# A change to a kernel

A Trainium2 kernel in raw Bass. Each change is traced through the code before it is run; then its result is given, and at the end why.

## The inputs

The reference program's inputs, by name, type and shape:

~~~text
L0_attn_x: float32 [1, 2048, 128]
L0_attn_time_decay: float32 [128, 1]
L0_attn_time_first: float32 [128, 1]
L0_attn_time_mix: float32 [1, 1, 128]
L0_attn_Wk: float32 [128, 128]
L0_attn_Wv: float32 [128, 128]
L0_attn_Wr: float32 [128, 128]
L0_attn_Wo: float32 [128, 128]
L0_ffn_Wg: float32 [128, 8]
L0_ffn_bg: float32 [8]
L0_ffn_W1: float32 [8, 128, 512]
L0_ffn_b1: float32 [8, 512]
L0_ffn_W2: float32 [8, 512, 128]
L0_ffn_b2: float32 [8, 128]
L0_ffn_Ws1: float32 [1, 128, 512]
L0_ffn_bs1: float32 [1, 512]
L0_ffn_Ws2: float32 [1, 512, 128]
L0_ffn_bs2: float32 [1, 128]
L0_c: float32 [1, 128]
L0_wmod: float32 [128, 768]
L1_attn_Wq: float32 [128, 128]
L1_attn_bq: float32 [128]
L1_attn_Wk: float32 [128, 128]
L1_attn_bk: float32 [128]
L1_attn_Wv: float32 [128, 128]
L1_attn_bv: float32 [128]
L1_ffn_router_w: float32 [8, 128]
L1_ffn_wg: float32 [8, 128, 512]
L1_ffn_wu: float32 [8, 128, 512]
L1_ffn_wd: float32 [8, 512, 128]
L1_c: float32 [1, 128]
L1_wmod: float32 [128, 768]
~~~

## The kernel

This version passes the check below. Parts that the changes do not touch are left out, as marked.

~~~python
from contextlib import ExitStack, contextmanager
import concourse.bass as bass
from concourse import mybir
F32 = mybir.dt.float32
BF16 = mybir.dt.bfloat16
I32 = mybir.dt.int32
ALU = mybir.AluOpType
ACT = mybir.ActivationFunctionType
AX = mybir.AxisListType
D = 128
NT = 2048
TB = 512
NB = NT // TB
NTILE = NT // 128
E = 8
F = 512
FC = F // 128
H = 16
DK = D // H
# ... lines 20 to 33 left out
XW = 256
XT = 2 * NT // XW + E - 1
XB = 4
XG = 6
NCHUNK = 2 * XT
WX = F + FC * D + FC + D
TD, TF, TM, C0, C1, BQ, BK = range(7)
SA, CA, GA, SB, CB, GB = range(6)
class Shared:
# ... lines 43 to 52 stand in the diff
        last = dve.bn_aggr(S.moments[:, 4 * b + u, :], S.stats[:, 4 * b + u, :])
    last.then_inc(S.ln_moments, 1)
# ... lines 55 to 61 left out
def rows_normal(eng, S, k, b):
    eng.wait_ge(S.ln_root, NB * k + b + 1)
    for u in range(4):
        t = 4 * b + u
        last = eng.tensor_scalar(S.hn[:, t, :], S.x_tok[:, t, :], S.moments[:, t, 0:1], S.inv_sd[:, t:t + 1], ALU.subtract, ALU.mult)
    last.then_inc(S.hn_ready, 1)
def rows_turn(pe, S, k, b, bank):
    n = NB * k + b + 1
    pe.wait_ge(S.hn_ready, n)
    if n > 2:
        pe.wait_ge(S.h_ready, n - 2)
    for u in range(4):
        last = pe.transpose(bank[:, blk(u, 128)], S.hn[:, 4 * b + u, :], S.ident)
    last.then_inc(S.hn_turned, 1)
# ... lines 76 to 80 left out
    def link(ins):
        S.linked += 1
        ins.then_inc(S.link_sem, 1)
        eng.wait_ge(S.link_sem, S.linked)
    return link
def router_block(pe, S, logits_ps, router_w, k, b, done):
    pe.wait_ge(S.h_ready, NB * k + b + 1)
    for u in range(4):
        t = 4 * b + u
        last = pe.matmul(logits_ps[:, blk(t, E)], h_tile(S, k, t), router_w, start=True, stop=True)
    last.then_inc(done, 1)
def stage_mix(nc, S, A):
    with ExitStack() as ctx:
        sb = lambda n, s, d=F32: ctx.enter_context(nc.sbuf_tensor(n, s, d))
        ps = lambda n: ctx.enter_context(nc.psum_tensor(n, [128, TB], F32))
# ... lines 96 to 98 left out
        w_out = sb("w_out", [128, D])
        small = sb("small", [128, 16])
# ... lines 101 to 115 stand in the diff
        logits_ps, mod_ps = ps("logits0"), ps("mod_ps")
        decay, first, one_m_tm = small[:, 0:1], small[:, 1:2], small[:, 2:3]
        silu_c, c_exp = small[:, 4:6], small[:, 6:8]
        mods = S.mod[:, :].rearrange("p (l m) -> p l m", l=2)
        sem = S.sem
        w_in, wmix_in, c_exped, silu_done, mod_mm = sem("w_in"), sem("wmix_in"), sem("c_exped"), sem("silu_done"), sem("mod_mm")
# ... lines 122 to 128 stand in the diff
        def _(pool):
            pool.wait_ge(S.one_set, 1)
            for b in range(NB):
                rows_root(pool, S, 0, b)
            def bound_k(b):
                pool.wait_ge(k_copied, b + 1)
# ... lines 135 to 159 stand in the diff
            sp.dma_start(S.cols[:, :], A["cols"]).then_inc(S.cols_in, 16)
            sp.dma_start(S.x_tok[:, blk(0, 4), :], A["x_rows"][:, blk(0, 4), :]).then_inc(S.x_in[0], 16)
            sp.dma_start(wmod[:, 0, 0:2 * D], A["wmod"][:, 0, 0:2 * D]).then_inc(w_in, 16)
            sp.dma_start(S.consts[:, 0:128], A["consts"][:, 0:128]).then_inc(S.ident_in, 16)
            for b in range(1, NB):
                sp.dma_start(S.x_tok[:, blk(b, 4), :], A["x_rows"][:, blk(b, 4), :]).then_inc(S.x_in[b], 16)
# ... lines 166 to 168 left out
            sp.dma_start(S.wr0[:, :], A["wg0"]).then_inc(S.rest_in, 16)
# ... lines 170 to 175 stand in the diff
                             S.hn[:, blk(b, 4), :]).then_inc(S.h_stored, 16)
        @block.tensor
        def _(pe):
# ... lines 179 to 181 left out
            pe.wait_ge(w_in, 16)
# ... lines 183 to 188 left out
            def kvr(b):
                pe.wait_ge(S.h_ready, b + 1)
                for j, bank in enumerate((k_ps, v_ps, r_ps)):
                    if b:
                        pe.wait_ge((k_copied, kv_done, r_read)[j], b)
# ... lines 194 to 204 stand in the diff
            pe.wait_ge(S.rest_in, 64)
# ... lines 206 to 212 left out
            for n, j in enumerate((GA, GB, 6 + GB)):
                last = pe.matmul(mod_ps[:, 128 + 128 * n:256 + 128 * n], S.mod[:, j:j + 1].to_broadcast([128, 128]), S.ident,
                                 start=True, stop=True)
# ... lines 216 to 229 stand in the diff
            act.activation(c_exp, S.cols[:, C0:C1 + 1], ACT.Exp, scale=-1.0).then_inc(c_exped, 1)
            act.activation(first, S.cols[:, TF:TF + 1], ACT.Exp).then_inc(coef, 1)
            act.activation(decay, S.cols[:, TD:TD + 1], ACT.Exp).then_inc(coef, 1)
            act.wait_ge(coef, 2)
            act.activation(decay, decay, ACT.Exp, scale=-1.0).then_inc(coef, 1)
            act.wait_ge(S.one_set, 1)
# ... lines 236 to 266 stand in the diff
            dve.memset(sum_kv[:, 0:1], 0.0)
            dve.memset(sum_k[:, 0:1], 0.0)
            link(dve.memset(decay_row[:, :], 0.0))
# ... lines 270 to 274 left out
            dve.wait_ge(coef, 3)
            link(dve.tensor_scalar(decay_row[:, :], decay_row[:, :], decay, None, ALU.add))
            def stats(b):
# ... lines 278 to 308 left out
            def out_weights():
# ... lines 310 to 356 stand in the diff
def top2_vector(dve, S, link, R, layer):
    wide = lambda a: a.unsqueeze(2).to_broadcast([128, NTILE, E])
    rev = S.rev.unsqueeze(1).to_broadcast([128, NTILE, E])
# ... lines 360 to 365 left out
    def pick(src, top, hot):
# ... lines 367 to 375 left out
class Routing:
    def __init__(self, sb, k):
# ... lines 378 to 383 left out
        self.top1 = sb(f"rt{k}_top1", [128, NTILE])
        self.top2 = sb(f"rt{k}_top2", [128, NTILE])
def stage_gelu_moe(nc, S, A):
    with ExitStack() as ctx:
# ... lines 388 to 395 stand in the diff
        hit = sb("hit0", [128, 128])
# ... lines 397 to 408 left out
        chunk_f = sb("chunk_f0", [128, 2, NTILE])
        in_chunk = sb("in_chunk0", [128, 2, NTILE, NCHUNK])
        tagged = sb("tagged0", [128, 2, NTILE, 2, NCHUNK])
        row_f = sb("row_f0", [128, 2, NCHUNK])
        gates = sb("gates0", [128, NCHUNK])
        from_row = sb("from_row0", [128, NCHUNK], I32)
# ... lines 415 to 421 stand in the diff
        hid_sb = sb("hid_sb", [128, FC, TB])
        hid = [S.sd[:, blk(f)] for f in range(FC)] + [hid_sb[:, f, :] for f in range(FC)]
        in_part = S.y_tok
# ... lines 425 to 428 left out
        turn_ps, slot_ps = aside[:, 128:256], aside[:, 256:384]
        offset_ps, total_ps, start_ps, passed_ps = aside[:, 384:385], aside[:, 385:386], aside[:, 386:387], aside[:, 388:388 + XT + XB]
        map_ps = aside[:, 416:416 + 2 * NCHUNK]
        part_iota, chunk_iota = maps[:, 0:128], maps[:, 128:128 + NCHUNK]
# ... lines 433 to 469 stand in the diff
            def turn_sel():
                pe.wait_ge(sorted_0, 1)
                pe.transpose(turn_ps, R.gate[:, :, :].rearrange("p e c -> p (e c)"), S.ident).then_inc(turned_0, 1)
# ... lines 473 to 482 left out
            def turn_slots():
                pe.wait_ge(sorted_0, 2)
                pe.wait_ge(w_row_ready, 1)
                pe.transpose(slot_ps, rank[:, :], S.ident).then_inc(turned_0, 1)
# ... lines 487 to 492 stand in the diff
                if n == 3:
                    last.then_inc(mapped, 1)
            def hidden_shared(b, f):
# ... lines 496 to 498 left out
                pe.matmul(hid_ps[n % 4][:, :], ws[:, blk(f, 128)], h_block(S, 1, b), start=True, stop=True).then_inc(hid_ready, 1)
# ... lines 500 to 580 left out
        def _(act):
# ... lines 582 to 584 left out
            for n in range(NB * FC):
# ... lines 586 to 588 left out
                act.activation(hid[n % (2 * FC)], hid_ps[n % 4][:, :], ACT.Gelu,
                               bias=ws[:, F + FC * D + n % FC:F + FC * D + n % FC + 1]).then_inc(gelu_done, 1)
            act.wait_ge(shared_used, NB * 4)
            for t in range(XT):
# ... lines 593 to 595 left out
                for f in range(FC):
                    act.wait_ge(hid_ready, FC * (NB + t) + f + 1)
                    act.activation(hid[FC * p + f][:, 0:XW], hid_ps[f][:, 0:XW], ACT.Gelu,
                                   bias=w[:, F + FC * D + f:F + FC * D + f + 1]).then_inc(gelu_done, 1)
        @block.vector
        def _(dve):
# ... lines 602 to 636 left out
            link(dve.tensor_copy(chunk_f[:, :, :], slot_chunk[:, :, :]))
            def add_shared(b):
                dve.wait_ge(shared_used, 4 * (b + 1))
# ... lines 640 to 650 stand in the diff
                                      part_iota.unsqueeze(1).to_broadcast([128, 8, 128]), ALU.is_equal).then_inc(tags_ready, 1)
            add_shared(0)
            dve.wait_ge(mapped, 1)
            row_ps, gate_ps = map_ps[:, 0:NCHUNK], map_ps[:, NCHUNK:2 * NCHUNK]
# ... lines 655 to 669 left out
            def scale(t):
# ... lines 671 to 689 left out
        def _(pool):
# ... lines 691 to 699 left out
            def scatter(t):
                pool.wait_ge(y_scaled, t + 1)
# ... lines 702 to 707 stand in the diff
                gather(t)
            for t in range(XT):
                if t + XG - 1 < XT:
                    gather(t + XG - 1)
                scatter(t)
Q_PARTS = (0, 0, 0, 1, 1, 2)
K_PARTS = (0, 1, 2, 0, 1, 0)
KP = DK * len(Q_PARTS)
KM = KP + 3
VW = DK + 1
HEAD_B = 64
def stage_qkv(nc, S, A):
# ... lines 720 to 747 stand in the diff
                    sp.dma_start(A["qk_parts"][j].rearrange("s d h t -> (d h) s t")[:, :, blk(b)],
# ... lines 749 to 755 stand in the diff
                    n = 2 * b + j
                    if n >= 2:
                        pe.wait_ge(rest_done, n - 1)
                    pe.matmul(qk_ps[j][:, :], wqkv[:, j, :], h_block(S, 2, b), start=True, stop=True).then_inc(qk_mm, 1)
# ... lines 760 to 764 left out
            def place(b):
                for j in range(2):
                    pe.wait_ge(part3, 2 * b + j + 1)
                    for p in range(2):
                        n = 4 * b + 2 * j + p
                        if n >= 2:
                            pe.wait_ge(placed, n - 1)
                        for s in range(3):
                            last = pe.matmul(pick_ps[n % 2][0:HEAD_B + KP, :], pick[:, j, p, s, :], parts[:, b % 2, j, s, :],
                                             start=(s == 0), stop=(s == 2))
                        last.then_inc(picked, 1)
            def turn(b):
                rows_turn(pe, S, 2, b, turn_ps[b % 2])
            turn(0)
            turn(1)
# ... lines 780 to 786 stand in the diff
            place(1)
            project(3)
            place(2)
# ... lines 790 to 795 stand in the diff
                act.activation(h_block(S, 2, b), turn_ps[b % 2][:, :], ACT.Identity, bias=S.mod[:, 6 + SA:7 + SA],
                               scale=S.mod[:, 6 + CA:7 + CA]).then_inc(S.h_ready, 1)
            def place(b):
                for j, op in enumerate((S.qop, S.kop)):
                    for p in range(2):
                        n = 4 * b + 2 * j + p
                        act.wait_ge(picked, n + 1)
                        rows = slice(0, HEAD_B + KP)
                        if j == 0:
                            act.activation(op[rows, p, blk(b)], pick_ps[n % 2][rows, :], ACT.Copy).then_inc(placed, 1)
                        else:
                            act.activation(op[rows, p, blk(b)], pick_ps[n % 2][rows, :], ACT.Identity,
                                           bias=one_col[rows, :]).then_inc(placed, 1)
            def first_parts(b):
                for j in range(2):
# ... lines 811 to 815 left out
                    act.activation(parts[:, b % 2, j, 0, :], qk_ps[j][:, :], ACT.Identity,
                                   bias=S.cols[:, BQ + j:BQ + j + 1]).then_inc(part1, 1)
# ... lines 818 to 830 left out
            for b in range(2, NB):
                first_parts(b)
                second_parts(b)
                place(b - 1)
            place(NB - 1)
        @block.vector
# ... lines 837 to 843 stand in the diff
                link(dve.tensor_tensor(x, x, S.y_tok[0][:, blk(b, 4), :], ALU.add))
                dve.tensor_tensor(x, x, S.y_tok[1][:, blk(b, 4), :], ALU.add).then_inc(S.x_ready, 1)
                dve.wait_ge(S.x_ready, NB + b + 1)
                rows_stats(dve, S, 2, b)
            def split(b):
                for j in range(2):
                    n = 2 * b + j
                    dve.wait_ge(part1, n + 1)
                    dve.scalar_tensor_tensor(rest[:, b % 2, j, :], qk_ps[j][:, :], S.cols[:, BQ + j:BQ + j + 1], parts[:, b % 2, j, 0, :],
                                             ALU.add, ALU.subtract).then_inc(rest_done, 1)
# ... lines 854 to 858 left out
                for j in range(2):
                    n = 2 * b + j
                    dve.wait_ge(part2, n + 1)
                    dve.tensor_tensor(parts[:, b % 2, j, 2, :], rest[:, b % 2, j, :], parts[:, b % 2, j, 1, :],
                                      ALU.subtract).then_inc(part3, 1)
            add_rows(0)
            add_rows(1)
            rows_normal(dve, S, 2, 0)
# ... lines 867 to 876 stand in the diff
        def _(pool):
# ... lines 878 to 880 left out
NU = len(UNITS)
TURN_DELAY = 3
HALVES = 2
# ... lines 884 to 890 left out
FIRST_STEP = [min(s for s, x in enumerate(STEPS) if x[0] == u) for u in range(NU)]
LAST_STEP = [max(s for s, x in enumerate(STEPS) if x[0] == u) for u in range(NU)]
# ... lines 893 to 909 left out
def interleave():
    seen, mask, tail, move, round_trip = 0.06, 0.55, 0.17, 0.1, 6.0
    taken, drawn, given, used = [None] * NCH, [None] * (QUAD * NS), [None] * (2 * NS), [None] * (HALVES * NS)
    copied, rows, turned, parts = [None] * NU, [None] * NU, [None] * NU, [None] * NU
# ... lines 914 to 922 left out
    while n <= NCH or m < 2 * NS or h < HALVES * NS:
# ... lines 924 to 949 left out
        if h < HALVES * NS and drawn[QUAD * (h // HALVES) + 3] is not None:
            u = STEPS[h // HALVES][0]
            first = h // HALVES == FIRST_STEP[u] and u
# ... lines 953 to 955 left out
        if not now:
            pick = min(ready, key=lambda k: ready[k])
            pe = ready[pick]
        elif "turn" in now:
            pick = "turn"
        elif "products" in now and dve > pe + 1.2 and act > pe + 0.8:
            pick = "products"
        elif "chunk" in now and ("scores" not in now or dve <= act):
            pick = "chunk"
        else:
            pick = "scores" if "scores" in now else "products"
# ... lines 967 to 1006 left out
def stage_attention(nc, S, A):
    with ExitStack() as ctx:
        sb = lambda n, s, d=F32: ctx.enter_context(nc.sbuf_tensor(n, s, d))
        ps = lambda n, s: ctx.enter_context(nc.psum_tensor(n, s, F32))
# ... lines 1011 to 1017 stand in the diff
        max_parts = sb("max_parts", [128, 2, 2, 3, 2, 4], BF16)
        max_turned = sb("max_turned", [48, 2, 128], BF16)
        probs = sb("probs", [128, NPROBS, QUAD, TB])
# ... lines 1021 to 1030 stand in the diff
        turn_ready, turn_done, max_stored = sem("turn_ready"), sem("turn_done"), sem("max_stored")
        max_rows_in = [sem(f"max_rows_in{k}") for k in range(ROWS_AHEAD)]
# ... lines 1033 to 1035 left out
        divided, o_turned, logits_done = sem("divided"), sem("o_turned"), sem("logits1")
        block = ctx.enter_context(nc.Block())
# ... lines 1038 to 1046 stand in the diff
                sp.dma_start(A["max_rows"][u].rearrange("a s p (r q) -> (a s p r) q", q=128),
                             max_turned[:, u % 2, :]).then_inc(max_stored, 16)
# ... lines 1049 to 1057 left out
            def sums(u):
                g = UNITS[u][1]
                sp.wait_ge(o_out[0], 64 * (u // 2 + 1))
                sp.wait_ge(o_out[1], 64 * ((u + 1) // 2))
                sp.dma_start(num[:, blk(g)], A["attn_sums"][:, 0:DK, blk(g)]).then_inc(sums_in[g], 16)
                sp.dma_start(den[:, blk(g)], A["attn_sums"][:, DK:VW, blk(g)].to_broadcast([H, DK, TB])).then_inc(sums_in[g], 16)
            for kind, u in dma_order:
                if kind == 0:
                    max_rows(u)
                else:
# ... lines 1068 to 1070 left out
                    if u == 0:
                        sp.dma_start(A["slots"].bitcast(I32).rearrange("(e r) w -> r e w", e=E),
                                     A["empty_slots"].unsqueeze(1).to_broadcast([ST * 128, E, ROW])).then_inc(S.dram_init, 16)
                        sp.dma_start(A["y_sum"].bitcast(I32).rearrange("(c p) w -> p c w", p=128),
# ... lines 1075 to 1081 stand in the diff
            def rows_max(a):
                return slice(HEAD_B * a, HEAD_B * a + KM)
            loaded = set([0])
            def chunk(n):
# ... lines 1086 to 1092 left out
                bank = max_ps[n % 2]
# ... lines 1094 to 1141 left out
            def products(h):
                s, half = h // HALVES, h % HALVES
                u, kind, kt, off = STEPS[s]
                i, g = UNITS[u]
                first, end = s == FIRST_STEP[u], s == LAST_STEP[u]
                if half == 0:
                    if first and u:
                        pe.wait_ge(o_free, u)
                    pe.wait_ge(st_free, QUAD * (s + 1))
                if kind == "diag":
                    pieces = [(kt + r, 128 * r, 128 * (r + 1)) for r in (2 * half, 2 * half + 1)]
                else:
                    middle = (off + TB) // 2
                    pieces = [(kt, (off, middle)[half], (middle, TB)[half])]
                for k, (tile, start, stop) in enumerate(pieces):
                    for j in range(QUAD):
                        last = pe.matmul(o_ps[32 * j:32 * j + VW, start:stop], S.v_all[:, tile, QUAD * i + j, :],
                                         probs[:, s % NPROBS, j, start:stop], start=(first and half == 0 and k == 0),
                                         stop=(end and half == HALVES - 1))
                last.then_inc(probs_free, 1)
# ... lines 1162 to 1323 left out
def stage_swiglu_moe(nc, S, A):
    with ExitStack() as ctx:
        sb = lambda n, s, d=F32: ctx.enter_context(nc.sbuf_tensor(n, s, d))
        ps = lambda n: ctx.enter_context(nc.psum_tensor(n, [128, TB], F32))
        R = S.R1
        token_id = S.token_id
# ... lines 1330 to 1349 left out
        y_tok = sb("y_tok", [128, NTILE, D])
# ... lines 1351 to 1359 left out
        turn_ps = y_ps[1][:, 0:128]
# ... lines 1361 to 1363 left out
        sem = S.sem
# ... lines 1365 to 1594 left out
def build(nc, A):
    with ExitStack() as ctx:
        S = Shared()
        sb = lambda n, s, d=F32: ctx.enter_context(nc.sbuf_tensor(n, s, d))
        S.sem = lambda n: ctx.enter_context(nc.semaphore(n))
        S.x_tok = sb("x_tok", [128, NTILE, D])
        S.hn = sb("hn", [128, NTILE, D])
        S.hT = [sb(f"hT{n}", [128, NT + 1]) for n in range(2)]
        S.sd = sb("sd_s", [128, NT])
        S.xc = sb("xc_s", [128, NT])
        S.y_tok = [S.xc[:, :].rearrange("p (t d) -> p t d", d=D), sb("y_second", [128, NTILE, D])[:, :, :]]
        S.stats = sb("stats", [128, NTILE, 6])
# ... lines 1607 to 1613 stand in the diff
        S.cols = sb("cols_s", [128, 7])
        S.mod = sb("mod_s", [128, 12])
        S.mean_w = sb("mean_w", [128, 128])
        S.consts = sb("consts_s", [128, A["consts"].shape[1]])
        S.ident = S.consts[:, 0:128]
        S.same_expert = S.consts[:, 128:256]
        S.earlier_tile = S.consts[:, 256:384]
        S.rev = S.consts[:, 384:392]
        at = 393 + ROUNDS
        S.earlier_expert, S.tile_sizes = S.consts[:, at:at + 128], S.consts[:, at + 128:at + 128 + E]
        at += 128 + E
        S.tile_numbers, S.row_number = S.consts[:, at:at + XT + XB], S.consts[:, at + XT + XB:at + XT + XB + 1]
        S.last_expert_row = S.consts[:, at + XT + XB + 1:at + XT + XB + 2]
        S.bits = sb("bits", [128, (ROUNDS + 1) * NCAND], I32)
        S.cols_in, S.const_in, S.ident_in = S.sem("cols_in"), S.sem("const_in"), S.sem("ident_in")
        S.one_set, S.rest_in, S.h_stored = S.sem("one_set"), S.sem("rest_in"), S.sem("h_stored")
        S.to_exp, S.exped = S.sem("to_exp"), S.sem("exped")
        S.token_id = sb("token_id", [128, NTILE], I32)
        S.dram_init = S.sem("dram_init")
        S.link_sem, S.linked = S.sem("link"), 0
        S.y_in = [S.sem(f"y_in{b}") for b in range(NB)]
        S.x_ready, S.h_ready = S.sem("x_ready"), S.sem("h_ready")
        S.ln_stats, S.ln_moments, S.ln_eps, S.ln_root = S.sem("ln_stats"), S.sem("ln_moments"), S.sem("ln_eps"), S.sem("ln_root")
        S.hn_ready, S.hn_turned = S.sem("hn_ready"), S.sem("hn_turned")
        S.x_in = [S.sem(f"x_in{b}") for b in range(NB)]
        stage_mix(nc, S, A)
        S.kop = sb("kop", [128, NPAIR, NT], BF16)
        S.k_ones = S.sem("k_ones")
# ... lines 1642 to 1674 left out
    both = lambda n, m: np.concatenate([g[f"L0_ffn_{n}"], g[f"L0_ffn_{m}"]], axis=0)
# ... lines 1676 to 1683 left out
    maps = np.concatenate([wide(part), wide(np.arange(NCHUNK)), 1 + 2 * NT + part[:, None] + 128 * np.arange(NCHUNK)[None, :],
                           1 + row_of, 1 + NT + row_of], axis=1).astype(f32)
# ... lines 1686 to 1705 left out
    A = {n: nc.dram_tensor(f"in_{n}", a.shape, F32, kind="ExternalInput").ap() for n, a in arrays.items()}
# ... lines 1707 to 1714 left out
        A[n] = nc.dram_tensor(f"in_{n}", a.shape, I32, kind="ExternalInput").ap()
    later_query = np.where(part[None, :] < part[:, None], -BIG, 0.0)
    arrays["causal_t"] = cc(np.stack([np.tile(later_query[:, None, :], (1, 4, 1)), np.tile(np.eye(128)[:, None, :], (1, 4, 1))], axis=1)
                            .astype(ml_dtypes.bfloat16))
    A["causal_t"] = nc.dram_tensor("in_causal_t", (128, 2, 4, 128), BF16, kind="ExternalInput").ap()
    pick = np.zeros((128, 2, 2, 3, HEAD_B + KP), ml_dtypes.bfloat16)
    for j, rows in enumerate((Q_PARTS, K_PARTS)):
# ... lines 1722 to 1727 left out
    A["pick"] = nc.dram_tensor("in_pick", pick.shape, BF16, kind="ExternalInput").ap()
    arrays["one_col"] = cc(((part % HEAD_B >= KP) & (part % HEAD_B < KM)).astype(f32)[:, None])
    A["one_col"] = nc.dram_tensor("in_one_col", (128, 1), F32, kind="ExternalInput").ap()
    A["h_rows0"] = nc.dram_tensor("h_rows0", (NT, D), F32, kind="Internal").ap()
    A["y_two0"] = nc.dram_tensor("y_two0", (1 + 2 * NT + NCHUNK * 128, D), F32, kind="Internal").ap()
# ... lines 1733 to 1741 left out
~~~

## The check

Each version is built for the chip and then run in the instruction-level simulator with its race detector on. The run must end, and the outputs must be finite and agree with the reference within bounds. A version can fail by a data race, a semaphore race, a deadlock, NaN or inf, wrong values, a read of memory that it has not written, or a refusal by the build. The simulator fills memory that was never written with NaN and refuses most reads of bytes that still belong to an earlier tile.

## Change 1, to the kernel above

~~~diff
--- before.py
+++ after.py
@@ -43,10 +43,11 @@
     pass
 def blk(b, n=TB):
     return slice(b * n, (b + 1) * n)
-def rows_stats(dve, S, k, b):
+def rows_stats(dve, S, k, b, bank=None):
     n = NB * k + b + 1
     for u in range(4):
-        last = dve.bn_stats(S.stats[:, 4 * b + u, :], S.x_tok[:, 4 * b + u, :])
+        rows = S.x_tok[:, 4 * b + u, :] if bank is None else bank[:, blk(u, 128)]
+        last = dve.bn_stats(S.stats[:, 4 * b + u, :], rows)
     last.then_inc(S.ln_stats, 1)
     dve.wait_ge(S.ln_stats, n)
     for u in range(4):
@@ -101,15 +102,16 @@
         k_raw = sb("k_raw", [128, 2, TB])
         kf = sb("kf", [128, 2, TB])
         k_exp = sb("k_exp", [128, 2, TB])
-        r_exp = sb("r_exp", [128, 2, TB])
+        r_exp = sb("r_exp", [128, TB])
         kv = sb("kv", [128, 2, TB])
         r_plus_1 = sb("r_plus_1", [128, 2, TB])
         sum_kv = sb("sum_kv", [128, NT + 1])
         sum_k = sb("sum_k", [128, NT + 1])
         decay_row = sb("decay_row", [128, TB])
-        kv_first = sb("kv_first", [128, TB])
-        wkv = sb("wkv", [128, TB])
-        wk = sb("wk", [128, TB])
+        kv_first = sb("kv_first", [128, 2, TB])
+        k_first = sb("k_first", [128, 2, TB])
+        wkv = sb("wkv", [128, 2, TB])
+        wk = sb("wk", [128, 2, TB])
         rwkv = sb("rwkv", [128, 2, TB])
         turn_ps = [ps("turn0"), ps("turn1")]
         k_ps, v_ps, r_ps, o_ps = ps("k_ps"), ps("v_ps"), ps("r_ps"), ps("o_ps")
@@ -122,7 +124,8 @@
         coef, kvr_ready, k_copied, kmin_done = sem("coef"), sem("kvr_ready"), sem("k_copied"), sem("kmin_done")
         mods_done, w_ready = sem("mods_done"), sem("w_ready")
         kr_exped, kv_done, r_read, rwkv_ready, o_ready = sem("kr_exped"), sem("kv_done"), sem("r_read"), sem("rwkv_ready"), sem("o_ready")
-        scanned, kv_firsted, wkv_ready, r_plus = sem("scanned"), sem("kv_firsted"), sem("wkv_ready"), sem("r_plus")
+        scanned, summed, kv_firsted, wkv_ready, r_plus = sem("scanned"), sem("summed"), sem("kv_firsted"), sem("wkv_ready"), sem("r_plus")
+        k_firsted, wk_added, wk_ready, x_placed = sem("k_firsted"), sem("wk_added"), sem("wk_ready"), sem("x_placed")
         logits_done = sem("logits0")
         block = ctx.enter_context(nc.Block())
         @block.gpsimd
@@ -135,25 +138,33 @@
                 if b >= 2:
                     pool.wait_ge(kr_exped, b - 1)
                 pool.tensor_scalar(kf[:, b % 2, :], k_raw[:, b % 2, :], 60.0, None, ALU.min).then_inc(kmin_done, 1)
-            def weigh_first(b):
-                pool.wait_ge(kv_done, b + 1)
-                pool.tensor_scalar(kv_first[:, :], kv[:, b % 2, :], first, None, ALU.mult).then_inc(kv_firsted, 1)
+            def weigh(b):
+                pool.wait_ge(k_firsted, b + 1)
+                pool.wait_ge(summed, b + 1)
+                if b >= 2:
+                    pool.wait_ge(rwkv_ready, b - 1)
+                pool.tensor_tensor(wk[:, b % 2, :], k_first[:, b % 2, :], sum_k[:, blk(b)], ALU.add).then_inc(wk_added, 1)
+                pool.wait_ge(wk_added, b + 1)
+                pool.wait_ge(r_plus, b + 1)
+                pool.tensor_tensor(wk[:, b % 2, :], wk[:, b % 2, :], r_plus_1[:, b % 2, :], ALU.mult).then_inc(wk_ready, 1)
             def add_before(b):
                 pool.wait_ge(kv_firsted, b + 1)
                 pool.wait_ge(scanned, b + 1)
-                if b:
-                    pool.wait_ge(rwkv_ready, b)
-                pool.tensor_tensor(wkv[:, :], kv_first[:, :], sum_kv[:, blk(b)], ALU.add).then_inc(wkv_ready, 1)
-            pool.wait_ge(coef, 3)
+                if b >= 2:
+                    pool.wait_ge(rwkv_ready, b - 1)
+                pool.tensor_tensor(wkv[:, b % 2, :], kv_first[:, b % 2, :], sum_kv[:, blk(b)], ALU.add).then_inc(wkv_ready, 1)
             bound_k(0)
+            bound_k(1)
+            weigh(0)
+            add_before(0)
             for b in range(NB):
-                weigh_first(b)
+                if b + 2 < NB:
+                    bound_k(b + 2)
                 if b + 1 < NB:
-                    bound_k(b + 1)
-                add_before(b)
+                    weigh(b + 1)
+                    add_before(b + 1)
                 if b:
                     rows_root(pool, S, 1, b - 1)
-                    rows_normal(pool, S, 1, b - 1)
             rows_root(pool, S, 1, NB - 1)
         @block.sync
         def _(sp):
@@ -170,6 +181,16 @@
             sp.dma_start(S.bgB[:, :], A["bg0"].to_broadcast([128, E])).then_inc(S.rest_in, 16)
             sp.dma_start(S.consts[:, 128:], A["consts"][:, 128:]).then_inc(S.const_in, 16)
             sp.dma_start(S.bits[:, :], A["bits"]).then_inc(S.const_in, 16)
+            sp.dma_start(S.ws[:, :], A["wx0"][E * 128:(E + 1) * 128, :]).then_inc(S.ws_in, 16)
+            sp.dma_start(S.b2s[:, :, :], A["bs2"]).then_inc(S.ws_in, 16)
+            sp.dma_start(S.maps[:, :], A["maps0"]).then_inc(S.ws_in, 16)
+            sp.dma_start(S.wqkv[:, :, :], A["wqkv"]).then_inc(S.qkv_in, 16)
+            sp.dma_start(S.bvB[:, :], A["bv"].to_broadcast([128, D])).then_inc(S.qkv_in, 16)
+            sp.dma_start(S.pick[:, :, :, :, :], A["pick"]).then_inc(S.qkv_in, 16)
+            sp.dma_start(S.one_col[:, :], A["one_col"]).then_inc(S.qkv_in, 16)
+            sp.dma_start(S.causal_t[:, :, :, :], A["causal_t"]).then_inc(S.causal_in, 16)
+            sp.dma_start(S.wr1[:, :], A["wr1"]).then_inc(S.causal_in, 16)
+            sp.dma_start(S.token_id[:, :], A["token_id"]).then_inc(S.causal_in, 16)
             for b in range(NB):
                 sp.wait_ge(S.hn_ready, NB + b + 1)
                 sp.dma_start(A["h_rows0"].rearrange("(p t) d -> p t d", t=NTILE)[:, blk(b, 4), :],
@@ -194,11 +215,13 @@
                     pe.matmul(bank[:, :], w_now[:, j, :], h_block(S, 0, b), start=True, stop=False)
                     pe.matmul(bank[:, :], w_before[:, j, :], S.hT[0][:, blk(b)], start=False, stop=True).then_inc(kvr_ready, 1)
             def out(b):
-                pe.wait_ge(rwkv_ready, b + 1)
                 if b:
                     pe.wait_ge(S.x_ready, b)
+                    pe.wait_ge(S.ln_stats, NB + b)
+                pe.matmul(o_ps[:, :], S.ident, S.x_tok[:, blk(b, 4), :], start=True, stop=False)
+                pe.wait_ge(rwkv_ready, b + 1)
                 for u in range(4):
-                    last = pe.matmul(o_ps[:, blk(u, 128)], rwkv[:, b % 2, blk(u, 128)], w_out[:, :], start=True, stop=True)
+                    last = pe.matmul(o_ps[:, blk(u, 128)], rwkv[:, b % 2, blk(u, 128)], w_out[:, :], start=False, stop=(u == 3))
                 last.then_inc(o_ready, 1)
             pe.wait_ge(w_ready, 2)
             kvr(0)
@@ -216,14 +239,16 @@
             last.then_inc(mod_mm, 1)
             pe.wait_ge(w_ready, 3)
             for b in range(NB):
-                if b and b + 1 < NB:
-                    kvr(b + 1)
+                if b + 2 < NB:
+                    kvr(b + 2)
+                if b >= 2:
+                    rows_turn(pe, S, 1, b - 2, turn_ps[b % 2])
                 out(b)
-                if b:
-                    rows_turn(pe, S, 1, b - 1, turn_ps[(b - 1) % 2])
-                    router_block(pe, S, logits_ps, S.wr0[:, :], 1, b - 1, logits_done)
-            rows_turn(pe, S, 1, NB - 1, turn_ps[(NB - 1) % 2])
-            router_block(pe, S, logits_ps, S.wr0[:, :], 1, NB - 1, logits_done)
+                if b >= 2:
+                    router_block(pe, S, logits_ps, S.wr0[:, :], 1, b - 2, logits_done)
+            for b in (NB - 2, NB - 1):
+                rows_turn(pe, S, 1, b, turn_ps[b % 2])
+                router_block(pe, S, logits_ps, S.wr0[:, :], 1, b, logits_done)
         @block.scalar
         def _(act):
             act.wait_ge(S.cols_in, 16)
@@ -236,31 +261,68 @@
             def place(k, b, scale, shift):
                 act.wait_ge(S.hn_turned, NB * k + b + 1)
                 act.activation(h_block(S, k, b), turn_ps[b % 2][:, :], ACT.Identity, bias=shift, scale=scale).then_inc(S.h_ready, 1)
-            def exponents(b):
+            def copy_k(b):
                 act.wait_ge(kvr_ready, 3 * b + 1)
                 if b >= 2:
-                    act.wait_ge(rwkv_ready, b - 1)
+                    act.wait_ge(kmin_done, b - 1)
                 act.activation(k_raw[:, b % 2, :], k_ps[:, :], ACT.Copy).then_inc(k_copied, 1)
+            def exp_k(b):
+                act.wait_ge(kmin_done, b + 1)
+                if b >= 2:
+                    act.wait_ge(summed, b - 1)
+                    act.wait_ge(kv_done, b - 1)
+                    act.wait_ge(wk_ready, b - 1)
+                act.activation(k_exp[:, b % 2, :], kf[:, b % 2, :], ACT.Exp).then_inc(kr_exped, 1)
+                act.wait_ge(kr_exped, b + 1)
+                act.activation(k_first[:, b % 2, :], k_exp[:, b % 2, :], ACT.Identity, bias=S.tiny[:, :], scale=first).then_inc(k_firsted, 1)
+            def exp_r(b):
                 act.wait_ge(kvr_ready, 3 * b + 3)
-                act.activation(r_exp[:, b % 2, :], r_ps[:, :], ACT.Exp, scale=-1.0).then_inc(r_read, 1)
+                if b:
+                    act.wait_ge(r_plus, b)
+                act.activation(r_exp[:, :], r_ps[:, :], ACT.Exp, scale=-1.0).then_inc(r_read, 1)
                 act.wait_ge(r_read, b + 1)
-                act.activation(r_plus_1[:, b % 2, :], r_exp[:, b % 2, :], ACT.Identity, bias=S.one[:, :]).then_inc(r_plus, 1)
-                act.wait_ge(kmin_done, b + 1)
-                act.activation(k_exp[:, b % 2, :], kf[:, b % 2, :], ACT.Exp).then_inc(kr_exped, 1)
+                if b >= 2:
+                    act.wait_ge(wk_ready, b - 1)
+                act.activation(r_plus_1[:, b % 2, :], r_exp[:, :], ACT.Identity, bias=S.one[:, :]).then_inc(r_plus, 1)
+            def weigh_first(b):
+                act.wait_ge(kv_done, b + 1)
+                if b >= 2:
+                    act.wait_ge(wkv_ready, b - 1)
+                act.activation(kv_first[:, b % 2, :], kv[:, b % 2, :], ACT.Identity, bias=S.zero[:, :], scale=first).then_inc(kv_firsted, 1)
+            def keep_x(b):
+                act.wait_ge(o_ready, b + 1)
+                act.activation(S.x_tok[:, blk(b, 4), :], o_ps[:, :].rearrange("p (t d) -> p t d", d=D), ACT.Copy).then_inc(S.x_ready, 1)
             act.wait_ge(mods_done, 2)
             for b in range(NB):
                 place(0, b, S.mod[:, CA:CA + 1], S.mod[:, SA:SA + 1])
-            exponents(0)
-            exponents(1)
+            act.wait_ge(coef, 3)
+            copy_k(0)
+            exp_k(0)
+            exp_r(0)
+            copy_k(1)
+            weigh_first(0)
+            exp_k(1)
+            exp_r(1)
             act.wait_ge(mods_done, 3)
             for b in range(NB):
+                if b + 1 < NB:
+                    weigh_first(b + 1)
                 if b + 2 < NB:
-                    exponents(b + 2)
+                    copy_k(b + 2)
+                if b >= 2:
+                    place(1, b - 2, S.mod[:, CB:CB + 1], S.mod[:, SB:SB + 1])
+                if b + 2 < NB:
+                    exp_k(b + 2)
+                    exp_r(b + 2)
+                keep_x(b)
+            for b in (NB - 2, NB - 1):
                 place(1, b, S.mod[:, CB:CB + 1], S.mod[:, SB:SB + 1])
         @block.vector
         def _(dve):
             link = make_link(dve, S)
             dve.memset(S.minus_half[:, :], -0.5)
+            dve.memset(S.zero[:, :], 0.0)
+            dve.memset(S.tiny[:, :], 1e-9)
             dve.memset(S.one[:, :], 1.0).then_inc(S.one_set, 1)
             dve.memset(S.mean_w[:, :], 1.0 / D)
             dve.memset(S.hT[0][:, 0:1], 0.0)
@@ -310,47 +372,49 @@
                 dve.wait_ge(mod_mm, 3)
                 link(dve.tensor_copy(S.gate_rows[:, :, :], mod_ps[:, 128:512].rearrange("p (g d) -> p g d", g=3)))
                 dve.tensor_tensor(w_out[:, :], wmix[:, 3, :], S.gate_rows[:, 0, :], ALU.mult).then_inc(w_ready, 1)
-            def products(b):
+            def sums(b):
+                new = slice(1 + b * TB, 1 + (b + 1) * TB)
                 dve.wait_ge(kr_exped, b + 1)
+                if b:
+                    dve.wait_ge(summed, b)
+                    dve.wait_ge(scanned, b)
+                dve.tensor_tensor_scan(sum_k[:, new], decay_row[:, :], k_exp[:, b % 2, :], sum_k[:, b * TB:b * TB + 1],
+                                       ALU.mult, ALU.add).then_inc(summed, 1)
                 dve.wait_ge(kvr_ready, 3 * b + 2)
+                if b >= 2:
+                    dve.wait_ge(kv_firsted, b - 1)
                 dve.tensor_tensor(kv[:, b % 2, :], k_exp[:, b % 2, :], v_ps[:, :], ALU.mult).then_inc(kv_done, 1)
                 dve.wait_ge(kv_done, b + 1)
-            def scans(b):
-                new = slice(1 + b * TB, 1 + (b + 1) * TB)
-                if b:
-                    dve.wait_ge(scanned, b)
                 dve.tensor_tensor_scan(sum_kv[:, new], decay_row[:, :], kv[:, b % 2, :], sum_kv[:, b * TB:b * TB + 1],
                                        ALU.mult, ALU.add).then_inc(scanned, 1)
-                link(dve.tensor_tensor_scan(sum_k[:, new], decay_row[:, :], k_exp[:, b % 2, :], sum_k[:, b * TB:b * TB + 1],
-                                            ALU.mult, ALU.add))
             def quotient(b):
-                link(dve.scalar_tensor_tensor(wk[:, :], k_exp[:, b % 2, :], first, sum_k[:, blk(b)], ALU.mult, ALU.add))
-                dve.wait_ge(r_plus, b + 1)
-                link(dve.scalar_tensor_tensor(wk[:, :], wk[:, :], 1e-9, r_plus_1[:, b % 2, :], ALU.add, ALU.mult))
-                link(dve.reciprocal(wk[:, :], wk[:, :]))
+                dve.wait_ge(wk_ready, b + 1)
+                link(dve.reciprocal(wk[:, b % 2, :], wk[:, b % 2, :]))
                 dve.wait_ge(wkv_ready, b + 1)
                 if b >= 2:
                     dve.wait_ge(o_ready, b - 1)
-                dve.tensor_tensor(rwkv[:, b % 2, :], wkv[:, :], wk[:, :], ALU.mult).then_inc(rwkv_ready, 1)
-                dve.wait_ge(rwkv_ready, b + 1)
-            def add_to_x(b):
+                dve.tensor_tensor(rwkv[:, b % 2, :], wkv[:, b % 2, :], wk[:, b % 2, :], ALU.mult).then_inc(rwkv_ready, 1)
+            def stats_again(b):
                 dve.wait_ge(o_ready, b + 1)
-                x = S.x_tok[:, blk(b, 4), :]
-                dve.tensor_tensor(x, x, o_ps[:, :].rearrange("p (t d) -> p t d", d=D), ALU.add).then_inc(S.x_ready, 1)
+                rows_stats(dve, S, 1, b, o_ps)
+            def normal_again(b):
                 dve.wait_ge(S.x_ready, b + 1)
-                rows_stats(dve, S, 1, b)
-            products(0)
-            scans(0)
+                rows_normal(dve, S, 1, b)
+            sums(0)
             modulations()
-            quotient(0)
+            sums(1)
             out_weights()
-            for b in range(1, NB):
-                products(b)
-                scans(b)
-                add_to_x(b - 1)
+            for b in range(NB):
+                if b and b + 1 < NB:
+                    sums(b + 1)
+                if b >= 2:
+                    normal_again(b - 2)
                 quotient(b)
-            add_to_x(NB - 1)
-            rows_normal(dve, S, 1, NB - 1)
+                if b:
+                    stats_again(b - 1)
+            normal_again(NB - 2)
+            stats_again(NB - 1)
+            normal_again(NB - 1)
             dve.wait_ge(logits_done, NB)
             link(dve.tensor_tensor(S.R0.p[:, :, :], logits_ps[:, 0:128].rearrange("p (t e) -> p t e", e=E),
                                    S.bgB[:, :].unsqueeze(1).to_broadcast([128, NTILE, E]), ALU.add))
@@ -388,8 +452,7 @@
         sb = lambda n, s, d=F32: ctx.enter_context(nc.sbuf_tensor(n, s, d))
         ps = lambda n: ctx.enter_context(nc.psum_tensor(n, [128, TB], F32))
         R = S.R0
-        maps = sb("maps0", [128, 128 + 2 * NCHUNK + 2 * NTILE])
-        b2s = sb("b2s", [1, 4, D])
+        maps, b2s, ws = S.maps, S.b2s, S.ws
         b2g = sb("b2g", [1, 4, D])
         one_row = sb("one_row", [1, 128])
         w2g = sb("w2g", [128, FC, D])
@@ -415,7 +478,6 @@
         to_row = sb("to_row0", [128, NCHUNK], I32)
         x_rows = sb("x_rows0", [128, XG, 2, D])
         x_slots = sb("x_slots0", [128, 3, XW])
-        ws = sb("w_shared", [128, WX])
         wx = [sb(f"wx_{p}", [128, WX]) for p in range(XB)]
         y_tmp = sb("y_tmp", [128, 2, D])
         y_rows = sb("y_rows0", [128, 3, 2, D])
@@ -433,37 +495,28 @@
         spare_row = maps[:, 128 + NCHUNK:128 + 2 * NCHUNK]
         row_tag = maps[:, 128 + 2 * NCHUNK:].rearrange("p (k t) -> p k t", k=2)
         sem = S.sem
-        ws_in, ws_gated = sem("ws_in"), sem("ws_gated")
+        ws_in, ws_gated = S.ws_in, sem("ws_gated")
         sorted_0, turned_0 = sem("sorted0"), sem("turned0")
         counted, totalled = sem("counted0"), sem("totalled0")
         w_row_ready = sem("w_row")
         tags_ready, mapped, rows_ready = sem("tags0"), sem("mapped0"), sem("rows_ready0")
+        in_chunk_ready, tagged_1 = sem("in_chunk_ready"), sem("tagged_1")
         wx_in = [sem(f"wx_in{p}") for p in range(XB)]
         x_in = [sem(f"x_in0_{p}") for p in range(XG)]
         x_turned, x_copied = sem("x_turned0"), sem("x_copied0")
         hid_ready, gelu_done = sem("hid_ready0"), sem("gelu0")
         shared_used, shared_read = sem("shared_used"), sem("shared_read")
         y_ready, y_based, y_scaled = sem("y_ready0"), sem("y_based0"), sem("y_scaled0")
-        y_out = [sem(f"y_out0_{p}") for p in range(3)]
+        y_out = S.y_out
         block = ctx.enter_context(nc.Block())
         @block.sync
         def _(sp):
-            sp.dma_start(ws[:, :], A["wx0"][E * 128:(E + 1) * 128, :]).then_inc(ws_in, 16)
-            sp.dma_start(b2s[:, :, :], A["bs2"]).then_inc(ws_in, 16)
-            sp.dma_start(maps[:, :], A["maps0"]).then_inc(ws_in, 16)
             sp.wait_ge(w_row_ready, 1)
             for t in range(XT):
                 if t >= XB:
                     sp.wait_ge(y_scaled, t - XB + 1)
                 row = sp.value_load(w_row[0:1, t:t + 1], min_val=0, max_val=(E - 1) * 128)
                 sp.dma_start(wx[t % XB][:, :], A["wx0"][bass.ds(row, 128), :]).then_inc(wx_in[t % XB], 16)
-            for p in range(3):
-                sp.wait_ge(y_out[p], 32 * len(range(p, XT, 3)))
-            for b in range(NB):
-                for k in range(2):
-                    sp.dma_start(S.y_tok[k][:, blk(b, 4), :],
-                                 A["y_two0"][1 + k * NT:1 + (k + 1) * NT, :].rearrange("(p t) d -> p t d", t=NTILE)[:, blk(b, 4), :]
-                                 ).then_inc(S.y_in[b], 16)
         @block.tensor
         def _(pe):
             pe.wait_ge(S.const_in, 32)
@@ -487,6 +540,8 @@
             def maps_of(n):
                 k, half = n // 2, n % 2
                 pe.wait_ge(tags_ready, n + 1)
+                if k:
+                    pe.wait_ge(tagged_1, 2)
                 for t in range(8 * half, 8 * half + 8):
                     last = pe.matmul(map_ps, in_part[k][:, t, :], tagged[:, k, t, :, :].rearrange("p a c -> p (a c)"),
                                      start=(n == 0 and t == 0), stop=(n == 3 and t == NTILE - 1))
@@ -640,11 +695,13 @@
                 x = S.x_tok[:, blk(b, 4), :]
                 dve.tensor_tensor(x, x, shared_ps[b % 3][:, :].rearrange("p (t d) -> p t d", d=D), ALU.add).then_inc(shared_read, 1)
             wide_c = lambda a, n: a.unsqueeze(2).to_broadcast([128, n, NCHUNK])
-            for k, top in enumerate((R.top1, R.top2)):
-                link(dve.tensor_tensor(in_chunk[:, k, :, :], wide_c(chunk_f[:, k, :], NTILE),
-                                       chunk_iota.unsqueeze(1).to_broadcast([128, NTILE, NCHUNK]), ALU.is_equal))
-                for c, tag in enumerate((row_tag[:, k, :], top[:, :])):
-                    link(dve.tensor_tensor(tagged[:, k, :, c, :], in_chunk[:, k, :, :], wide_c(tag, NTILE), ALU.mult))
+            for k in range(2):
+                dve.tensor_tensor(in_chunk[:, k, :, :], wide_c(chunk_f[:, k, :], NTILE),
+                                  chunk_iota.unsqueeze(1).to_broadcast([128, NTILE, NCHUNK]), ALU.is_equal).then_inc(in_chunk_ready, 1)
+            dve.wait_ge(in_chunk_ready, 2)
+            for c, tag in enumerate((row_tag[:, 0, :], R.top1[:, :])):
+                link(dve.tensor_tensor(tagged[:, 0, :, c, :], in_chunk[:, 0, :, :], wide_c(tag, NTILE), ALU.mult))
+            for k in range(2):
                 for half in range(2):
                     ts = slice(8 * half, 8 * half + 8)
                     dve.tensor_tensor(in_part[k][:, ts, :], part_f[:, k, ts].unsqueeze(2).to_broadcast([128, 8, 128]),
@@ -702,6 +759,10 @@
                 for c in range(2):
                     pool.indirect_dma_start(A["y_two0"], bass.IndirectOffsetOnAxis(to_row[:, 2 * t + c:2 * t + c + 1], 0),
                                             y_rows[:, t % 3, c, :], None).then_inc(y_out[t % 3], 16)
+            pool.wait_ge(in_chunk_ready, 2)
+            for c, tag in enumerate((row_tag[:, 1, :], R.top2[:, :])):
+                pool.tensor_tensor(tagged[:, 1, :, c, :], in_chunk[:, 1, :, :], tag.unsqueeze(2).to_broadcast([128, NTILE, NCHUNK]),
+                                   ALU.mult).then_inc(tagged_1, 1)
             pool.wait_ge(S.h_stored, 16 * NB)
             pool.wait_ge(rows_ready, 3)
             for t in range(XG - 1):
@@ -720,28 +781,29 @@
     with ExitStack() as ctx:
         sb = lambda n, s, d=F32: ctx.enter_context(nc.sbuf_tensor(n, s, d))
         ps = lambda n: ctx.enter_context(nc.psum_tensor(n, [128, TB], F32))
-        wqkv = sb("wqkv", [128, 3, D])
-        bvB = sb("bvB", [128, D])
+        wqkv, bvB, pick, one_col = S.wqkv, S.bvB, S.pick, S.one_col
         rest = sb("qk_rest", [128, 2, 2, TB])
         parts = sb("parts_sb", [128, 2, 2, 3, TB], BF16)
-        pick = sb("pick", [128, 2, 2, 3, HEAD_B + KP], BF16)
-        one_col = sb("one_col", [128, 1])
         turn_ps = [ps("turn3a"), ps("turn3b")]
         qk_ps = [ps("qk0"), ps("qk1")]
         v_ps = [ps("v0"), ps("v1")]
         pick_ps = [ps("pick0"), ps("pick1")]
         sem = S.sem
-        w_in, qk_mm, part1, rest_done, part2, part3 = (
-            sem("w_in3"), sem("qk_mm"), sem("part1"), sem("rest_done"), sem("part2"), sem("part3"))
-        pick_in, picked, placed = sem("pick_in"), sem("picked"), sem("placed")
+        qk_mm, part1, rest_done, part2, part3 = (
+            sem("qk_mm"), sem("part1"), sem("rest_done"), sem("part2"), sem("part3"))
+        picked, placed = sem("picked"), sem("placed")
         v_mm, v_done = sem("v_mm"), sem("v_done")
         block = ctx.enter_context(nc.Block())
+        def load_y(eng, k):
+            for p in range(3):
+                eng.wait_ge(S.y_out[p], 32 * len(range(p, XT, 3)))
+            for b in range(NB):
+                eng.dma_start(S.y_tok[k][:, blk(b, 4), :],
+                              A["y_two0"][1 + k * NT:1 + (k + 1) * NT, :].rearrange("(p t) d -> p t d", t=NTILE)[:, blk(b, 4), :]
+                              ).then_inc(S.y_in[b], 16)
         @block.sync
         def _(sp):
-            sp.dma_start(wqkv[:, :, :], A["wqkv"]).then_inc(w_in, 16)
-            sp.dma_start(bvB[:, :], A["bv"].to_broadcast([128, D])).then_inc(w_in, 16)
-            sp.dma_start(pick[:, :, :, :, :], A["pick"]).then_inc(pick_in, 16)
-            sp.dma_start(one_col[:, :], A["one_col"]).then_inc(pick_in, 16)
+            load_y(sp, 0)
             for b in range(NB):
                 for j in range(2):
                     sp.wait_ge(part3, 2 * b + j + 1)
@@ -749,7 +811,7 @@
                                  parts[:, b % 2, j, :, :]).then_inc(S.parts_out[b % 2], 16)
         @block.tensor
         def _(pe):
-            pe.wait_ge(w_in, 32)
+            pe.wait_ge(S.qkv_in, 64)
             def project(b):
                 pe.wait_ge(S.h_ready, 2 * NB + b + 1)
                 for j in range(2):
@@ -780,7 +842,6 @@
             project(0)
             turn(2)
             project(1)
-            pe.wait_ge(pick_in, 32)
             turn(3)
             place(0)
             project(2)
@@ -790,6 +851,7 @@
             place(3)
         @block.scalar
         def _(act):
+            load_y(act, 1)
             act.wait_ge(S.k_ones, NQ)
             def shift(b):
                 act.wait_ge(S.hn_turned, 2 * NB + b + 1)
@@ -837,7 +899,7 @@
         def _(dve):
             link = make_link(dve, S)
             dve.memset(S.v_all[:, :, :, DK:VW], 1.0)
-            dve.wait_ge(w_in, 32)
+            dve.wait_ge(S.qkv_in, 64)
             def add_rows(b):
                 dve.wait_ge(S.y_in[b], 32)
                 x = S.x_tok[:, blk(b, 4), :]
@@ -867,10 +929,10 @@
             add_rows(2)
             rows_normal(dve, S, 2, 1)
             add_rows(3)
+            rows_normal(dve, S, 2, 2)
             split(0)
-            rows_normal(dve, S, 2, 2)
+            rows_normal(dve, S, 2, 3)
             split(1)
-            rows_normal(dve, S, 2, 3)
             split(2)
             split(3)
         @block.gpsimd
@@ -1011,7 +1073,7 @@
         num, den = S.sd, S.hT[0]
         o_sb = S.xc[:, 0:2 * TB].rearrange("p (a t) -> p a t", a=2)
         chunk_max = sb("chunk_max", [128, 2, 4, NB + 1, 2, 2])
-        causal_t = sb("causal_t", [128, 2, 4, 128], BF16)
+        causal_t, wr1 = S.causal_t, S.wr1
         later, same = causal_t[:, 0, :, :], causal_t[:, 1, :, :]
         neg_max = sb("neg_max", [128, 2, 4, 2, 2])
         max_rest = sb("max_rest", [128, 4, 2, 2])
@@ -1021,10 +1083,9 @@
         max_ps = [ps(f"max{n}", [128, 2, TB]) for n in range(2)]
         st_ps = [ps(f"st{n}", [128, TB]) for n in range(3)]
         o_ps = ps("o_acc", [128, TB])
-        wr1 = sb("wr1", [128, E])
         o_turn_ps, h_turn_ps, logits_ps = max_ps[0][:, 0, :], max_ps[0][:, 1, :], max_ps[1][:, 0, 0:128]
         sem = S.sem
-        causal_in, o_zeroed = sem("causal_in"), sem("o_zeroed")
+        o_zeroed = sem("o_zeroed")
         ops_in = [None] + [sem(f"ops_in{i}") for i in range(1, NQ)]
         scores_ready, chunk_done = sem("scores_ready"), sem("chunk_done")
         neg_max_ready, split, parts_ready = sem("neg_max"), sem("max_split"), sem("max_parts")
@@ -1038,9 +1099,6 @@
         slots, dma_order, late = interleave()
         @block.sync
         def _(sp):
-            sp.dma_start(causal_t[:, :, :, :], A["causal_t"]).then_inc(causal_in, 16)
-            sp.dma_start(wr1[:, :], A["wr1"]).then_inc(causal_in, 16)
-            sp.dma_start(S.token_id[:, :], A["token_id"]).then_inc(causal_in, 16)
             def max_rows(u):
                 i, g = UNITS[u]
                 sp.wait_ge(turn_done, u + 1)
@@ -1075,7 +1133,7 @@
                                      A["empty_slots"][0:128, 0:D].unsqueeze(1).to_broadcast([128, NTILE + ST, D])).then_inc(S.dram_init, 16)
         @block.tensor
         def _(pe):
-            pe.wait_ge(causal_in, 48)
+            pe.wait_ge(S.causal_in, 48)
             pe.wait_ge(o_zeroed, 3)
             def rows(a):
                 return slice(HEAD_B * a, HEAD_B * a + KP)
@@ -1607,7 +1665,16 @@
         S.moments = sb("moments", [128, NTILE, 2])
         S.inv_sd = sb("inv_sd", [128, NTILE])
         S.minus_half = sb("minus_half", [128, 4])
-        S.one = sb("one", [128, 1])
+        S.one, S.zero, S.tiny = sb("one", [128, 1]), sb("zero", [128, 1]), sb("tiny", [128, 1])
+        S.ws, S.b2s = sb("w_shared", [128, WX]), sb("b2s", [1, 4, D])
+        S.maps = sb("maps0", [128, 128 + 2 * NCHUNK + 2 * NTILE])
+        S.wqkv, S.bvB = sb("wqkv", [128, 3, D]), sb("bvB", [128, D])
+        S.pick = sb("pick", [128, 2, 2, 3, HEAD_B + KP], BF16)
+        S.one_col = sb("one_col", [128, 1])
+        S.causal_t = sb("causal_t", [128, 2, 4, 128], BF16)
+        S.wr1 = sb("wr1", [128, E])
+        S.ws_in, S.qkv_in, S.causal_in = S.sem("ws_in"), S.sem("qkv_in"), S.sem("causal_in")
+        S.y_out = [S.sem(f"y_out0_{p}") for p in range(3)]
         S.gate_rows = sb("gate_rows", [128, 3, D])
         S.wr0, S.bgB = sb("wg0", [128, E]), sb("bgB", [128, E])
         S.R0, S.R1 = Routing(sb, 0), Routing(sb, 1)
~~~

### Trace

1. Hunks in diff order.
- `rows_stats` gains `bank`.
- Mix buffers: `r_exp` becomes single. `kv_first`, `k_first`, `wkv`, `wk` are two deep.
- New semaphores: `summed`, `k_firsted`, `wk_added`, `wk_ready`, `x_placed`.
- Pool: `weigh`, `add_before`, new order.
- SP: ten later-stage loads move into mix.
- PE: `out` adds x through `S.ident` into `o_ps`. `kvr` and the turns are reordered.
- ACT: split exponent helpers, `weigh_first`, `keep_x`, `S.zero` and `S.tiny`.
- DVE: `sums`, `quotient`, `stats_again`, `normal_again`.
- Gelu stage: shared weights become S members, `tagged[:, 1]` moves to Pool, the y loads leave.
- QKV: `load_y` on SP and ACT, `qkv_in` at 64, splits reordered.
- Attention: `causal_t`, `wr1`, `causal_in` become S members. Build: the new allocations.

2. `out(b)` arithmetic. The identity product `start=True` on all 512 columns of `o_ps` yields x. The four products `start=False` then cover columns 0-127 to 384-511. Does any slice overwrite? The first product set the bits of all 512 columns, and the Trainium skill's PSUM page says a later matmul adds where the bit is set. x + out results, as in the old add. Output is one 2 KiB bank. The moving view has 4 x 128 = 512 elements against 512 columns. Whether the builder wants identical ranks is not printed.

3. Reuse of `o_ps`. Readers are ACT `keep_x(b)` (`S.x_ready`) and DVE `stats_again(b)` (`S.ln_stats`). `out(1)` waits `x_ready >= 1` and `ln_stats >= 5`; `out(3)` waits 3 and 7. `ln_stats` holds 4 from the first norm, and each block adds one. Both readers are covered before the identity product overwrites.

4. Are the two readers ordered with each other? Both wait only for `o_ready >= b + 1`. Neither waits for the other before its PSUM read, so `keep_x(0)` and `bn_stats` for block 0 can overlap on one bank. The same skill page calls even ACT and DVE reads of one bank and quadrant together a collision on silicon. The bytes are only read, so an address-based race detector has no conflicting pair. Whether the simulator models a read-read collision cannot be settled from the lines. This stays open as the main risk.

5. x writes. `keep_x(b)` overwrites the x block after `o_ready`, which follows the PE identity read. The first norm's readers finished before `h_ready`, on which `kvr` depends. `normal_again(b)` waits `x_ready >= b+1` and, inside `rows_normal`, `ln_root >= 5+b`. Closed.

6. Double buffers, trip b=2 (slot 0).
- `k_raw`: `kmin_done >= 1`. `kf`: `kr_exped >= 1`.
- `k_exp`: `summed >= 1`, `kv_done >= 1`, `wk_ready >= 1`. The last implies `k_firsted >= 1`, so ACT's own read is past too, and it also frees `k_first`.
- `r_exp`: `r_plus >= 2`. `r_plus_1`: `wk_ready >= 1`.
- `kv`: `kv_firsted >= 1`, and `scanned >= 2` covers the scan.
- `kv_first`: `wkv_ready >= 1`. `wk` and `wkv`: `rwkv_ready >= 1`. `rwkv`: `o_ready >= 1`.
All slots are guarded; b=3 repeats with slot 1.

7. Same-engine reads after writes. Pool waits `wk_added >= b+1` between its add and multiply, ACT waits `kr_exped >= b+1` and `r_read >= b+1`, and DVE waits `kv_done >= b+1` and links the reciprocal. Scan carries: `summed >= b`, `scanned >= b`. `S.tiny` and `S.zero` are set before the `S.one` memset that increments `one_set`, and ACT waits for that; VectorE is strict FIFO by the skill.

8. Formula. Old: (k_exp*first + sum_k + 1e-9) * r_plus_1. New: `k_first` is k_exp*first + 1e-9, then + sum_k, then times r_plus_1. Only rounding differs. `sum_k[:, blk(b)]` needs column b*512, written by block b-1 or the memset.

9. Deadlock, start. ACT `copy_k(0)`, `exp_k(0)`, `exp_r(0)`, `copy_k(1)`: Pool's `bound_k(1)` needs `k_copied >= 2`, which ACT gives without `weigh`. DVE `sums(0)` gives `kv_done` 1 for `weigh_first(0)`. `sums(1)` needs `kr_exped` 2 and `kvr_ready` 5. The old loop started its calls at `kvr(2)`, so `kvr(1)` lies in the omitted lines before it, and the GA product comes after those. `out_weights` then gives `w_ready` 3.

10. Loop b=0. PE `kvr(2)` needs `k_copied`, `kv_done`, `r_read` of 2, all earlier. Pool `bound_k(2)` follows ACT `copy_k(2)`; `exp_k(2)` needs `wk_ready` 1 from the earlier `weigh(0)`. `quotient(0)` frees `out(0)`, and `keep_x(0)` follows.
b=1: `kvr(3)` needs `kv_done` 3 from `sums(2)`, which needs `kr_exped` 3: available. `quotient(1)` uses Pool's trip 0. `stats_again(0)` then gives `ln_moments` 5 for Pool's root.
b=2: `sums(3)` needs `kr_exped` 4; Pool does `bound_k(3)` ahead of `weigh(2)`, so no cycle. `rows_turn(1,0)` needs `hn_ready` 5 from `normal_again(0)`, whose root follows `weigh(2)` with `rwkv_ready >= 1`.
b=3: `out(3)` needs `ln_stats` 7 from `stats_again(2)`, after `quotient(3)`, which of `o_ready` needs only 2. Tail turns use `h_ready >= 5` and 6, supplied by `place(1,0)` and `place(1,1)`. No cycle.

11. Tags. DVE makes `in_chunk` for k=0 and 1 (`in_chunk_ready` 2). Pool multiplies slice 1 twice (`tagged_1` 2). PE waits 2 before any k=1 map product. `row_tag` and `top2` precede the DVE increments, and slices 0 and 1 are disjoint. Pool's operands are all SBUF.

12. Does leaving out the `y_out` waits free `y_rows` under live DMAs? In QKV, ACT waits all three counts in `load_y` before it writes `parts`, and DVE's `rest` follows `part1`. DVE's `v_all` memset has no wait, and its allocation line is left out. If it took gelu space after a NPAIR-sized qop (32 KiB), it would reach about 41 KiB. `in_chunk` (5888 bytes) and `tagged` (11776) plus b2g, w2g, one_row and hit put `to_row` beyond 22 KiB, where qop would lie, and `x_rows`, `x_slots` and the four `wx` after it put `y_rows` beyond 50 KiB. No overlap of `v_all` with them shows.

13. `y_in[b]` receives 16 from SP and 16 from ACT, and DVE waits for the full 32. `y_two0` reads follow the scatters on both queues. `qkv_in` has four loads, 64; `ws_in` and `causal_in` three each, 48. `one_col` is used after `picked`, behind PE's 64 wait.

14. DVE order in QKV: `rows_normal(2,3)` now precedes `split(1)` and needs only statistics already made, so PE `turn(3)` is served sooner. Persistent growth is roughly 14 KiB in every stage; the totals are left out and cannot be formed.

15. Forecast: every printed data dependence and slot closes, and no wait cycle appears. The riskiest new access is the shared `o_ps`: its overwrite is closed by `pe.wait_ge(S.ln_stats, NB + b)` together with `x_ready`. The unordered pair of reads is the remaining doubt, then the unseen space total. A pass is expected.

Verdict before the run: it passes the check (chance of passing: 70 in 100).

### Result

The version failed with a data race.

~~~text
PsumBankConflict: PSUM bank conflict (core 0): DVE READ(o_ps) and the earlier Activation READ(o_ps) both use PSUM bank 5, partitions 0-31, and nothing orders them: the earlier instruction is Activation instruction #26 and engine DVE is only synchronized with Activation instructions through #22.
Prior Instruction I-388 : ACT Activation wait:S[o_ready]>=1 out=[dt.float32@x_tok_set:[[2048, 128], [1, 512]]] in=[dt.float32@o_ps_set:[[512, 128], [1, 512]], 0, 1, 0] func=ActivationFunctionType.Copy  update:S[x_ready]++1
Current Instruction I-570 : DVE BNStats wait:S[o_ready]>=1 out=[dt.float32@stats_set:[[96, 128], [1, 6]]] in=[dt.float32@o_ps_set:[[512, 128], [1, 128]]] 
~~~

## Trying a fix

Step 4 found this unordered pair: I-388 is `keep_x(0)` on ACT and I-570 is `bn_stats` in `stats_again(0)`, both released by `o_ready>=1`. DVE knows ACT only through #22, before #26. `stats_again` needs an `S.x_ready` wait before its `o_ps` read.

~~~diff
--- before.py
+++ after.py
@@ -397,4 +397,5 @@
             def stats_again(b):
                 dve.wait_ge(o_ready, b + 1)
+                dve.wait_ge(S.x_ready, b + 1)
                 rows_stats(dve, S, 1, b, o_ps)
             def normal_again(b):
~~~

`keep_x(b)` raises `S.x_ready` to b + 1 when its read ends, so the statistics follow it in every block, and `out(b + 1)` already waits for both. `keep_x(b)` precedes everything on ACT that needs `stats_again(b)`, so the new wait closes no cycle, and it takes no space. The remaining risk is a fault hidden behind this one, chiefly the scatter's buffers reused under `v_all` in the QKV stage, whose allocation is left out. A pass is likelier than not. Chance of passing: 72 in 100.

The patched version passed the check.

The run confirms that the added `S.x_ready` wait ends the conflict and adds no deadlock; the patched version was not run on a chip. The patch cures the fault and keeps the change, giving up only the overlap of `keep_x(b)` with `stats_again(b)`. The retained `o_ready` wait there is now redundant. Another place to mend is `keep_x`, which could wait for `S.ln_stats` instead; that form was not run. The run showed no fault from the `v_all` reuse.

## Why change 1 failed

The deciding rule is stated by the message and by the Trainium skill's PSUM page: two different engines may not use one bank and quadrant together, reads included.

Before change 1, DVE alone read the bank, in `add_to_x`, and `bn_stats` read `S.x_tok`.

A chip is at risk too: the page records colliding readers mostly getting wrong data. Whether this pair would overlap in time there was not tested.

The trace in hindsight. Step 4 cited the right page, but kept the pair only as an open risk, because "The bytes are only read, so an address-based race detector has no conflicting pair." That assumed a detector which compares bytes. The result counts a PSUM bank conflict as a data race, which the text of the check does not spell out. By the page's rule the printed code already held the fault.

Step 3 proved that the next PE write follows both readers, which says nothing about the readers against each other. Step 15 nevertheless let that wait support a pass. The patched version leaves it in place and passes once the readers are ordered.

Step 14's "roughly 14 KiB in every stage" holds for the persistent buffers, but it is not the net growth of each stage. The gelu stage already held `ws`, `b2s` and `maps`, 7680 bytes together, so its growth from the moved buffers is nearer 7 KiB.

To carry over. When a change lets a second engine access a PSUM bank and quadrant, check that something orders the two accesses with each other even if both only read, because the rule covers a ScalarE read against a VectorE read.
